# A change to a kernel

A Trainium2 kernel in raw Bass. Each change is traced through the code before it is run; then its result is given, and at the end why.

## The inputs

From the reference program:

~~~python
kernel_name = 'mk_cond_seq_d4_seqx_r4_bf9d7d'
~~~

The reference program's inputs, by name, type and shape:

~~~text
x: float32 [4, 512, 288]
cond_1152: float32 [4, 288]
L0_cond_w_adaln: float32 [288, 1728]
L0_cond_b_adaln: float32 [1728]
L0_cond_w_qkv: float32 [288, 864]
L0_cond_b_qkv: float32 [864]
L0_cond_w_proj: float32 [288, 288]
L0_cond_b_proj: float32 [288]
L0_cond_w_gate: float32 [288, 4]
L0_cond_w1: float32 [4, 288, 1152]
L0_cond_b1: float32 [4, 1152]
L0_cond_w2: float32 [4, 1152, 288]
L0_cond_b2: float32 [4, 288]
L1_cond_qkv_w: float32 [288, 864]
L1_cond_qkv_b: float32 [864]
L1_cond_out_w: float32 [288, 288]
L1_cond_out_b: float32 [288]
L1_cond_w1: float32 [288, 1152]
L1_cond_b1: float32 [1152]
L1_cond_w2: float32 [1152, 288]
L1_cond_b2: float32 [288]
L1_cond_ada_w: float32 [288, 1728]
L1_cond_ada_b: float32 [1728]
L2_cond_W_qkv: float32 [288, 864]
L2_cond_b_qkv: float32 [864]
L2_cond_W_proj: float32 [288, 288]
L2_cond_b_proj: float32 [288]
L2_cond_W_fc1: float32 [288, 1152]
L2_cond_b_fc1: float32 [1152]
L2_cond_W_fc2: float32 [1152, 288]
L2_cond_b_fc2: float32 [288]
L2_cond_W_ada: float32 [288, 1728]
L2_cond_b_ada: float32 [1728]
L3_cond_P: float32 [288, 64]
L3_cond_W: float32 [2016, 288]
L3_cond_b: float32 [2016]
~~~

## The kernel

This version passes the check below. Parts that the changes do not touch are left out, as marked.

~~~python
import concourse.bass as bass
from concourse import mybir
from contextlib import ExitStack
F32 = mybir.dt.float32
F32R = mybir.dt.float32r
U32 = mybir.dt.uint32
BF16 = mybir.dt.bfloat16
I32 = mybir.dt.int32
ALU = mybir.AluOpType
ACT = mybir.ActivationFunctionType
AX = mybir.AxisListType
ADD = bass.bass_isa.ReduceOp.add
B, N, C = 4, 512, 288
TOK = B * N
HEADS, HD = 16, 18
HID = 4 * C
EXPERTS = 4
LAYERS = 3
P = 128
TT = N // P
NT = TOK // P
KC = C // P
TAIL = C - KC * P
T3 = 3 * TAIL
TB = T3 + 2
HG = HEADS // 4
# ... lines 27 to 35 stand in the diff
LN_EPS = 1e-6
SCALE = float(HD) ** -0.5
# ... lines 38 to 63 left out
PARTS = 5
# ... lines 65 to 69 left out
PROJ_SLOTS = ((2, 6), (2, 7), (3, 0), (3, 1))
def build(nc, x, cond, layers, l3_P, l3_W, l3_b, out):
    ctx = ExitStack()
    with ctx:
        BASE = (nc.sbuf_base + 31) // 32 * 32
        top = [BASE]
        def at(name, shape, dt, offset):
            return nc.alloc_sbuf_tensor_at(name, shape, dt, offset=offset)
        def new(name, shape, dt):
            size = 2 if dt == BF16 else 4
            for n in shape[1:]:
                size *= n
            t = at(name, shape, dt, top[0])
            top[0] += (size + 31) // 32 * 32
            return t
# ... lines 85 to 89 left out
        XS = at("x_split", [P, B, 2, KC, N], F32R, xo)
# ... lines 91 to 104 stand in the diff
        L3J = at("l3_junk", [VP, C], F32, ra + 23040)
        UT0, UT1 = ra, ra + 22528
# ... lines 107 to 117 left out
        ET = at("e_t", [D3, C], F32, UT0 + 3200)
# ... lines 119 to 131 stand in the diff
        W2H = at("w2_hi", [P, HM, C], F32R, rb + 23040)
        W2L = at("w2_lo", [P, HM, C], F32R, rb + 33408)
        OH0 = at("o_hi0", [P, KC, N], F32R, rb + 40960)
        OL0 = at("o_lo0", [P, KC, N], F32R, rb + 45056)
# ... lines 136 to 157 left out
        WPH = new("wproj_hi", [P, KC, C], F32R)
        WPL = new("wproj_lo", [P, KC, C], F32R)
        WPT = new("wproj_tail", [TB, C], F32R)
# ... lines 161 to 193 left out
        CNT = small("chunks_ahead", [2, 4, EXPERTS])
# ... lines 195 to 205 left out
        MODC = new("mod_cols", [P, LAYERS, KC + 1, 4, B], F32)
        MV = new("ln_stats", [P, NT, 2], F32)
        BN6 = new("bn6", [P, TT, 6], F32)
        RST = new("rstd", [P, NT], F32)
# ... lines 210 to 218 stand in the diff
        WGR = new("wgate_raw", [P, KC + 1, EXPERTS], F32)
# ... lines 220 to 235 left out
        QC = new("qr_cols", [D3, 12], F32)
# ... lines 237 to 244 left out
        ZT = at("z_t", [D3, N], F32, ra + 22528)
        assert top[0] <= nc.sbuf_usable_end, (top[0], nc.sbuf_usable_end)
# ... lines 247 to 254 stand in the diff
        XTD = nc.dram_tensor("moe_rows_d", [TOK, C], F32, kind="Internal").ap()
        SLD = nc.dram_tensor("slot_tokens_d", [MOE_ROWS, 1], I32, kind="Internal").ap()
        YD = nc.dram_tensor("moe_out_d", [SLOT_ROWS, C], F32, kind="Internal").ap()
        def sem(name):
            return ctx.enter_context(nc.semaphore(name))
# ... lines 260 to 282 left out
        s_lo = sem("x_lo_made")
# ... lines 284 to 291 stand in the diff
        s_one = sem("ones_stored")
        s_or = sem("ones_row_loaded")
        s_ld = [sem(f"stacks_loaded{g}") for g in range(HG)]
        s_s = sem("scores_for_max")
# ... lines 296 to 302 stand in the diff
        s_ot = sem("o_t_copied")
# ... lines 304 to 379 left out
        s_zc = sem("last_z_copied")
# ... lines 381 to 387 stand in the diff
                return b if s == 0 else B + b
# ... lines 389 to 421 left out
        def qk_bank(l, b, m):
            return (0, 1, 3 if l == 2 and b == 0 else 7)[(QN * b + m) % 3]
# ... lines 424 to 432 stand in the diff
            return 16 * (4 + 8 * l)
# ... lines 434 to 437 left out
        def steps_beside(j):
            late = {0: 0, 1: 0, 2: 1, 3: 2, 4: 3, 5: 4, 6: 4, 7: 5}
            res = []
            for b in range(1, B):
                for k in range(O_STEPS):
                    at_ = HM * b - O_STEPS + k
                    if b == 1:
                        at_ = late.get(k, at_)
                    if at_ == j:
# ... lines 447 to 453 stand in the diff
            return [f for f, (a, _) in enumerate(SETS) if a == l]
        def steps_of(l):
            return UNITS * len(sets_of(l))
        def tile_pieces(j):
            t, m = divmod(j, HM)
            first, second = ((4, 6, 8), (5, 7)) if t == 0 else ((2, 5, 8), (4, 7))
# ... lines 460 to 501 left out
        def split_terms(H, L, T, XHi, XLo, XTa, wc, xc, tail):
            terms = []
            for c in range(KC):
                terms += [(H[:, c, wc], XHi[:, c, xc]), (L[:, c, wc], XHi[:, c, xc]), (H[:, c, wc], XLo[:, c, xc])]
            return terms + [(T[0:tail, wc], XTa[0:tail, xc])]
# ... lines 507 to 518 stand in the diff
        block = ctx.enter_context(nc.Block())
        @block.sync
        def _(sp):
            x_v = x.rearrange("b (t p) c -> b p t c", p=P)
            def load_k288(dst, w, bias, s):
                sp.dma_start(dst[:, 0:KC, :], w[0:KC * P, :].rearrange("(k p) n -> p k n", p=P)).then_inc(s, 16)
                for r in range(3):
                    sp.dma_start(dst[r * TAIL:(r + 1) * TAIL, KC, :], w[KC * P:C, :]).then_inc(s, 16)
                for r in range(2):
                    sp.dma_start(dst[T3 + r:T3 + r + 1, KC, :], bias.unsqueeze(0)).then_inc(s, 16)
            def load_ada(l, h):
                cols, s = slice(3 * C * h, 3 * C * (h + 1)), (s_ra, s_rb)[h]
                dst = ada(l)[h]
                sp.dma_start(dst[0:96, :, :], layers[l]["ada_w"][:, cols].rearrange("(k p) n -> p k n", p=96)).then_inc(s, 16)
# ... lines 533 to 559 left out
            def load_mods(l):
                sp.wait_ge(s_gd, mods_stored(l))
                with nc.allow_non_contiguous_dma("columns of the modulation"):
                    for h in range(2):
                        src = GD[l][3 * h:3 * h + 2]
                        dst = MODC[:, l, :, 2 * h:2 * h + 2, :].rearrange("p c v b -> p c (v b)")
# ... lines 566 to 680 left out
            with nc.allow_non_contiguous_dma("narrow gate weight"):
                sp.dma_start(WGR[:, 0:KC, :], wg[0:KC * P, :].rearrange("(k p) n -> p k n", p=P)).then_inc(s_wg, 16)
# ... lines 683 to 689 stand in the diff
                    sp.dma_start(SCD[:, 96 * k:96 * k + 96].rearrange("b p -> p b"), SC[0:96, k, :]).then_inc(s_scd, 16)
            for l in range(LAYERS):
# ... lines 692 to 723 stand in the diff
                    if l >= 1 and b == 0:
                        sp.wait_ge(*((s_cb, 2 * B) if l == 1 else (s_xr, NT * (sets_of(l - 1)[-1] + 1))))
                        load_gate(l, 1)
                    if l == 0 and b == 0:
# ... lines 728 to 743 stand in the diff
                f0 = first_set(l)
                def ffn_loads():
                    if l + 1 < LAYERS:
                        store_gates(l + 1)
                        sp.wait_ge(s_mod, l + 2)
                    else:
                        sp.wait_ge(s_wl, split_no["p", l] + 1)
                    load_w1(f0)
# ... lines 752 to 770 stand in the diff
                    load_mods(l + 1)
# ... lines 772 to 790 left out
        def _(gp):
# ... lines 792 to 805 left out
            half, mhalf, mone, nrm, sg, t_, w0, w_, rd = (QC[:, i:i + 1] for i in range(9))
# ... lines 807 to 812 left out
            def reflector(k):
                n, col = C - k, slice(k, k + 1)
# ... lines 815 to 841 left out
                step(gp.tensor_scalar(w_, w0, rd, QMN[:, col], ALU.mult, ALU.mult))
                settle()
                step(gp.tensor_tensor(QM1[:, 0, 0:C - k], pivot, w_.to_broadcast([D3, C - k]), ALU.mult))
# ... lines 845 to 854 stand in the diff
# ... lines 855 to 864 left out
# ... lines 865 to 871 stand in the diff
# ... lines 872 to 877 left out
            def scale_of_rows(b):
# ... lines 879 to 882 left out
                gp.tensor_tensor(RST[:, tiles], RST[:, tiles], MHF[:, :].to_broadcast([P, TT]), ALU.pow).then_inc(s_rs, 1)
# ... lines 884 to 895 left out
            def gather_rows(t):
# ... lines 897 to 904 left out
                for q in range(quarters(t)):
                    gp.indirect_dma_start(out=XROW[t % 2][:, q, 0:C], out_offset=None, in_=XTD[:, :],
                                          in_offset=bass.IndirectOffsetOnAxis(ap=TIX[t % 2][:, q:q + 1], axis=0)).then_inc(m_x[t % 2], 16)
            def gather(k, b):
# ... lines 909 to 915 left out
# ... lines 916 to 924 stand in the diff
# ... lines 925 to 948 left out
# ... lines 949 to 957 stand in the diff
        def _(act):
            def mod_row(g):
                if g == 0:
                    act.wait_ge(s_m0, 2)
                    act.activation(GATES[0:B, 0, :], psum[0:B, 4, 0:C], ACT.Copy).then_inc(s_gr, 1)
                    return
                act.wait_ge(s_mod, 1)
                for q in (0, 2):
                    rows = slice(32 * q, 32 * q + B)
                    act.activation(GATES[rows, 1, :], psum[rows, 4, 0:C], ACT.Copy).then_inc(s_gr, 1)
# ... lines 968 to 984 left out
            def split_hi_first(l, kind, i):
                f, (a, z) = first_set(l), FIRST_TILES[kind][i]
                if kind == "1":
                    cols = slice(P * a, P * z)
# ... lines 989 to 998 left out
            def split_hi_tile(kind, t, i):
                if kind == "1m":
                    act.wait_ge(m_ra[i], 96 * t)
                    cols = slice(3 * P * i, 3 * P * (i + 1))
# ... lines 1003 to 1113 left out
            def turned(l, s, b, chunks=range(KC + 1)):
                n = tn(l, s, b)
                for c in chunks:
# ... lines 1117 to 1120 left out
                    src = psum[0:rows, chunk_bank(n, c), :]
                    if s == 1:
                        act.wait_ge(s_pj, o_parts_free(l, b))
                        H, _, T = o_parts(l, b)
                        dst = H[:, c, :] if c < KC else T[0:T3, :]
                        act.activation(dst, src, ACT.Copy).then_inc(s_hi, 1)
                        continue
                    act.activation(FX[0:rows, c, :], src, ACT.Identity,
                                   bias=MODC[0:rows, l, c, s, b:b + 1], scale=MODC[0:rows, l, c, s + 1, b:b + 1]).then_inc(s_fx, 1)
# ... lines 1130 to 1139 stand in the diff
                for t in range(TT):
                    act.activation(y[:, t, :], y[:, t, :], ACT.Identity, scale=LG[:, TT * b + t, k:k + 1]).then_inc(s_yw, 1)
            def qk_parts(l, b):
                for m in range(QN):
# ... lines 1144 to 1152 left out
                    if m == QN - 1 and b < B - 1:
                        values(l, b, (0, 1))
                    act.wait_ge(s_qk, i + 1)
# ... lines 1156 to 1165 stand in the diff
                    values(l, b, (2, 3))
# ... lines 1167 to 1171 left out
            def values(l, b, tiles):
# ... lines 1173 to 1194 stand in the diff
                if l == 0:
# ... lines 1196 to 1211 left out
                else:
                    qk_parts(l, 0)
                    qk_parts(l, 1)
                qk_parts(l, 2)
# ... lines 1216 to 1227 stand in the diff
                f0, J = first_set(l), steps_of(l)
                split_hi_first(l, "1", 0)
                turned(l, 2, 0, (0, 1))
                o_t(l, B * HG - 1)
                split_hi_first(l, "1", 1)
                act.activation(SCT[:, 0, :], SCT[:, 1, :], ACT.Gelu_apprx_tanh)
                for j in range(J):
# ... lines 1235 to 1239 left out
                    act.activation(HF[:, i % 2, :], bk(i % 2), ACT.Gelu_apprx_tanh).then_inc(s_g, 1)
# ... lines 1241 to 1278 left out
        def _(pe):
            def products(dst, terms, stop=True):
                for n, (a, r) in enumerate(terms):
                    i = pe.matmul(dst, a, r, start=(n == 0), stop=(n == len(terms) - 1))
                return i
# ... lines 1284 to 1333 left out
            def qkv(l, b, beside=None):
                pe.wait_ge(s_lo, tn(l, 0, b) + 1)
                for m in range(QN):
# ... lines 1337 to 1349 left out
                    cols = slice(P * m, P * m + chunk(m))
                    products(psum[0:chunk(m), qk_bank(l, b, m), :], split_terms(WQH, WQL, WQT, XS[:, b, 0], XS[:, b, 1], XT[:, N * b:N * b + N],
                                                                             cols, slice(0, N), TB)).then_inc(s_qk, 1)
# ... lines 1353 to 1358 left out
                for t in range(TT):
                    i = NT * l + TT * b + t
# ... lines 1361 to 1368 stand in the diff
                if u < 0:
                    return
                if u == 0:
                    pe.wait_ge(s_fx, 3 * tn(l, 1, 0))
                    pe.wait_ge(s_ld[0], LOAD * (B * l + 1))
# ... lines 1374 to 1435 stand in the diff
                if t == 0:
                    pe.wait_ge(s_ot, 16 * l + 4 * (b + 1))
                if b == 1 and t == 0:
                    pe.wait_ge(s_e, 256 * (l + 1))
# ... lines 1440 to 1448 left out
            def proj(l, b, t):
# ... lines 1450 to 1457 left out
                terms = split_terms(WPH, WPL, WPT, *parts, slice(0, C), slice(P * t, P * t + P), TB)
# ... lines 1459 to 1709 left out
            def u_step(n):
# ... lines 1711 to 1733 left out
                else:
                    for c in range(KC + 1):
                        rows = P if c < KC else TAIL
                        dst = psum[0:rows, 3, B * D3 * c:B * D3 * (c + 1)] if c < KC else psum[0:rows, 2, 0:B * D3]
# ... lines 1738 to 1767 left out
            for l in range(LAYERS):
# ... lines 1769 to 1791 left out
# ... lines 1792 to 1811 stand in the diff
# ... lines 1812 to 1842 left out
        def _(dve):
            steps = [0]
            def link(i):
                i.then_inc(s_dv, 1)
                steps[0] += 1
                dve.wait_ge(s_dv, steps[0])
# ... lines 1849 to 1859 left out
            def mod_cols(l):
                dve.wait_ge(s_ml, 160 * l)
# ... lines 1862 to 1870 stand in the diff
                        L, rows = WQT[:, :], slice(2 * TAIL, T3 + 1)
                    dve.tensor_tensor(qkv_cols(L[rows], w, True), qkv_cols(raw[rows], w, False),
                                      qkv_cols(H[rows], w, True).bitcast(F32), ALU.subtract).then_inc(s_wl, 1)
            def split_lo(key, raw, H, L, T):
                n = split_no[key]
                dve.wait_ge(s_wsp, n + 1)
                if T is None:
                    dve.tensor_tensor(L[:, :, :], raw, H[:, :, :].bitcast(F32), ALU.subtract).then_inc(s_wl, 1)
                    return
                dve.tensor_tensor(L[:, :, :], raw[:, 0:KC, :], H[:, :, :].bitcast(F32), ALU.subtract)
                dve.tensor_tensor(T[2 * TAIL:T3 + 1, :], raw[2 * TAIL:T3 + 1, KC, :], T[2 * TAIL:T3 + 1, :].bitcast(F32), ALU.subtract).then_inc(s_wl, 1)
# ... lines 1882 to 1910 left out
            def low(l, s, b):
                n = tn(l, s, b)
                dve.wait_ge(s_hi, 3 * n + 2)
                H, L, T, cols = XS[:, b, 0], XS[:, b, 1], XT, slice(N * b, N * b + N)
# ... lines 1915 to 1917 left out
            def low_o(l, b, chunks):
                n = tn(l, 1, b)
                H, L, T = o_parts(l, b)
# ... lines 1921 to 1924 left out
                for c in chunks:
# ... lines 1926 to 1928 left out
                    else:
                        rows = slice(TAIL, 2 * TAIL)
                        i = dve.tensor_tensor(T[rows, :], psum[rows, chunk_bank(n, c), :], T[rows, :].bitcast(F32), ALU.subtract)
                    i.then_inc(s_fx, 1)
# ... lines 1933 to 1984 stand in the diff
                dve.wait_ge(s_to, i + count)
# ... lines 1986 to 1989 left out
                src = psum[:, bank:bank + count, :].rearrange("p t (h d) -> p t h d", d=32)
# ... lines 1991 to 1993 left out
                dve.tensor_tensor(rows, src[:, :, :, 0:HD], rc.unsqueeze(3).to_broadcast([P, count, HEADS, HD]), ALU.mult).then_inc(s_on, count)
# ... lines 1995 to 1997 left out
            def turned_o(l):
                n = tn(l, 1, 0)
                def hi(c):
                    rows = P if c < KC else T3
                    dve.wait_ge(s_tr, 3 * n + c + 1)
                    dst = OH0[:, c, :] if c < KC else OX0[0:T3, :]
# ... lines 2004 to 2009 left out
            def attn_add(l, b, tiles):
# ... lines 2011 to 2014 left out
                bank = proj_bank(l, b, tiles[0])
# ... lines 2016 to 2021 left out
            def first_to_ffn(l):
                o_rows(l, 0, (0, 1, 2, 3))
                turned_o(l)
                for tiles in ((0, 1), (2, 3)):
                    attn_add(l, 0, tiles)
                    stats(0, l, 2, tiles)
                if l == 0:
                    for t in range(TT):
                        i = dve.tensor_scalar(XMR[0][:, t, :], XR[:, t, :], MV[:, t, 0:1], RST[:, t:t + 1], ALU.subtract, ALU.mult)
                    i.then_inc(s_xm, 1)
                else:
                    normalise(l, 2, 0)
# ... lines 2034 to 2392 left out
            def expm_step(n):
# ... lines 2394 to 2428 left out
                else:
# ... lines 2430 to 2432 left out
                    if n == EXPM_STEPS - 1:
                        link(i)
                        for h in range(2):
                            half = slice(D3 * h, D3 * h + D3)
                            i = dve.tensor_tensor(ROT[:, 2 * h:2 * h + 2, :], RR[half, 0, :, :], ID8[half, 0:2, :], ALU.subtract)
                i.then_inc(s_pv, 1)
            def u_step(n):
# ... lines 2440 to 2462 left out
                elif n == 16:
                    i = dve.tensor_tensor(UTT[:, :], ET[:, :], psum[0:D3, 3, 0:C], ALU.subtract)
                else:
# ... lines 2466 to 2472 stand in the diff
            link(i)
# ... lines 2474 to 2480 stand in the diff
            dve.wait_ge(s_sce, 1)
# ... lines 2482 to 2493 left out
            for l in range(LAYERS):
# ... lines 2495 to 2536 left out
                else:
# ... lines 2538 to 2542 left out
                    ffn_take(sets_of(l - 1)[-1], B - 1)
# ... lines 2544 to 2559 stand in the diff
                f0, J = first_set(l), steps_of(l)
# ... lines 2561 to 2629 left out
~~~

## The check

Each version is built for the chip and then run in the instruction-level simulator with its race detector on. The run must end, and the outputs must be finite and agree with the reference within bounds. A version can fail by a data race, a semaphore race, a deadlock, NaN or inf, wrong values, a read of memory that it has not written, or a refusal by the build. The simulator fills memory that was never written with NaN and refuses most reads of bytes that still belong to an earlier tile. The race detector takes semaphore waits and drains, with what follows from them, as order. Queue order serves between TensorE's matmuls and transposes, except in the row-tile case below; on another engine it does not order a compute instruction's write after an earlier compute instruction's read, whatever the distance. It also counts as data races, when nothing orders them, two engines on one PSUM bank and 32-partition quadrant, reads included; two matmuls from different row tiles of one tiling mode into one bank and quadrant; and two Pool instructions in which different Q7 cores both read or both write the same 16 partitions, the cores being counted from each operand's start partition. A wait on an engine's compute instruction covers its earlier compute instructions. Most reads of SBUF or PSUM bytes last written under another tensor's name are refused, padding included.

## Change 1, to the kernel above

~~~diff
--- before.py
+++ after.py
@@ -27,9 +27,10 @@
 QKC = 2 * C
 QN = (QKC + P - 1) // P
 HM = HID // P
-STK = 6 * HD
+STK = 3 * HD
+VW = HD + 1
 MODW = 3 * C // 2
-PART_RUNS = [(0, 0, 3), (3, 1, 2), (5, 2, 1)]
+HALF = P // 2
 XNW = KC * P + T3
 SETS = [(1, 0), (2, 0)]
 UNITS = B * HM
@@ -91,14 +92,13 @@
         OT = at("o_t", [P, B * HG, N], F32, xo)
         XT = new("x_tail", [TB, TOK], F32R)
         ra = region(32768)
-        Q6 = at("q_stack", [STK + 1, HG, 4, N], BF16, ra)
-        K6 = at("k_stack", [STK + 1, HG, 4, N], BF16, ra + 16384)
+        Q6 = at("q_stack", [HALF + STK + 1, HG, 2, N], F32R, ra)
+        K6 = at("k_stack", [HALF + STK + 1, HG, 2, N], F32R, ra + 16384)
         XN = [at("x_norm0", [P, TT, XNW], F32, ra), at("x_norm1", [P, TT, XNW], F32, ra + 9728)]
         OH_ = at("o_hi", [P, KC, N], F32R, ra + 5632)
         FX = at("x_mod", [P, KC + 1, N], F32, ra + 16384)
         OL = at("o_lo", [P, KC, N], F32R, ra + 22528)
         OX = at("o_tail", [TB, N], F32R, ra + 26624)
-        QR = at("qk_r", [P, 2, N], F32, ra + 28672)
         HF = at("hid_f", [P, 2, N], F32, ra + 28672)
         L3W = at("l3_w", [VP, VT_, C], F32, ra)
         SCB = at("silu_c_all", [P, B, C], F32, ra + 18432)
@@ -119,13 +119,10 @@
         GG = at("u_rot", [P, KC + 1, B * D3], F32, UT0 + 4352)
         rb = region(59392)
         PE_ = at("probs", [P, TT, 4, N], F32, rb)
-        VST = at("v_stage", [P, HG, TT, 4, 32], F32, rb + 32768)
-        V = at("v", [P, NT, C], F32, rb + 40960)
         WQH = at("wqkv_hi", [P, KC, HID], F32R, rb)
         WQL = at("wqkv_lo", [P, KC, HID], F32R, rb + 13824)
         WQT = at("wqkv_tail", [TB, HID], F32R, rb + 9216)
-        PT = [at("qk_parts", [P, 3, 3, N], BF16, rb + 23040), at("qk_parts_more", [P, 2, 3, N], BF16, ra + 22528),
-              at("qk_parts_late", [P, 2, 3, N], BF16, ra + 9728)]
+        PT = at("qk_parts", [P, QN, 2, N], F32R, rb + 32768)
         W1H = at("w1_hi", [P, KC, HID], F32R, rb)
         W1L = at("w1_lo", [P, KC, HID], F32R, rb + 13824)
         W1T = at("w1_tail", [TB, HID], F32R, rb + 9216)
@@ -210,9 +207,9 @@
         RSH = new("minus_half_var", [P, TT], F32)
         RSQ = new("rstd_square", [P, TT], F32)
         RC = new("recip", [P, TT, HEADS], F32)
-        MX = new("minus_max", [P, 2, 32], BF16)
-        MXT = new("minus_max_t", [P, 2, 32], BF16)
-        ONE = new("ones_bf", [16, HG, P], BF16)
+        MX = new("minus_max", [P, 2, 32], F32R)
+        MXT = new("minus_max_t", [P, 2, 32], F32)
+        ONE = new("ones", [P, 32], F32)
         SC = new("silu_c", [97, 3, B], F32)
         SCT = new("silu_tmp", [96, 2, 3 * B], F32)
         IDN = new("ident", [P, P], F32)
@@ -247,8 +244,8 @@
         psum = ctx.enter_context(nc.psum_tensor("psum", [P, 8, 512], F32))
         def bk(i):
             return psum[:, i, :]
-        QKD = [nc.dram_tensor(f"qk_parts_d{l}", [3, B, QKC, N], BF16, kind="Internal").ap() for l in range(LAYERS)]
-        ONED = nc.dram_tensor("ones_d", [HG, 16, P], BF16, kind="Internal").ap()
+        QKD = [nc.dram_tensor(f"qk_parts_d{l}", [2, B, QKC, N], F32, kind="Internal").ap() for l in range(LAYERS)]
+        ONED = nc.dram_tensor("ones_d", [1, HG * 2 * N], F32, kind="Internal").ap()
         GD = [nc.dram_tensor(f"mods_d{l}", [6, B, C], F32, kind="Internal").ap() for l in range(LAYERS)]
         VD = nc.dram_tensor("skew_d", [B, SKEW], F32, kind="Internal").ap()
         SCD = nc.dram_tensor("silu_d", [B, C], F32, kind="Internal").ap()
@@ -284,8 +281,6 @@
         s_qk = sem("qk_products")
         s_p1 = sem("qk_part0")
         s_r1 = sem("qk_rest")
-        s_p2 = sem("qk_part1")
-        s_p3 = sem("qk_part2")
         s_pd = [sem(f"qk_parts_stored{i}") for i in range(PARTS)]
         s_vm = sem("v_products")
         s_v = sem("v_copied")
@@ -296,7 +291,6 @@
         s_mx = sem("row_max_made")
         s_mc = sem("row_max_turned")
         s_mr = [sem(f"row_max_placed{g}") for g in range(2)]
-        s_vs = sem("v_staged")
         s_st = sem("scores_t")
         s_e = sem("probs_made")
         s_av = sem("probs_used")
@@ -381,7 +375,7 @@
         s_zo = sem("last_products")
         s_fin = sem("last_added")
         s_out = sem("stored")
-        LOAD = 16 * 2 * len(PART_RUNS)
+        LOAD = 16 * 8
         MLP_COLS = 16 * (KC + 1)
         def tn(l, s, b):
             if l == 0:
@@ -424,9 +418,13 @@
         def chunk(m):
             return min(P, QKC - P * m)
         def part(i):
-            b, m = i // QN % B, i % QN
-            where = PT[0][:, m] if m < 3 else PT[1 if b < 2 else 2][:, m - 3]
-            return where[0:chunk(m)]
+            return PT[0:chunk(i % QN), i % QN]
+        def half(hf, n):
+            return slice(HALF * hf, HALF * hf + n)
+        def values_of(b, t):
+            return OT[:, HG * b:HG * b + HG, P * t:P * t + P].rearrange("p g (h d) -> p g h d", d=32)
+        def head(v):
+            return v % 2, v // 2 % 2
         def parts_in(l, b):
             return 16 * (B * l + b + 1)
         def mods_stored(l):
@@ -447,7 +445,7 @@
                         res.append((b, k))
             return res
         def score_bank(v):
-            return (4, 5, 7)[v % 3] if v < 15 else 5
+            return (4, 5, 7)[v % 3]
         def first_set(l):
             return l - 1
         def sets_of(l):
@@ -507,12 +505,12 @@
         def ada(l):
             return [ADA0, ADA[1]] if l == 0 else ADA
         QKV_CHUNKS = [(RAWQ[:, c, :], WQH[:, c, :]) for c in range(KC)] + [(RAWQ[0:TB, KC, :], WQT[:, :])]
-        def part2_on_pool(i):
-            return QN <= i < QN * B or QN * (B + 1) <= i < QN * 2 * B
         def qkv_cols(w, i, by_channel):
+            if i == 2 and by_channel:
+                return w[:, 2 * C:2 * C + HEADS * VW].rearrange("p (h d) -> p h d", d=VW)[:, :, 0:HD]
             cols = w[:, C * i:C * (i + 1)]
             if i == 2:
-                return cols
+                return cols.rearrange("p (h d) -> p h d", d=HD)
             if by_channel:
                 return cols.rearrange("p (g d h) -> p g d h", g=HG, h=4)
             return cols.rearrange("p (g h d) -> p g d h", g=HG, d=HD)
@@ -683,7 +681,7 @@
                 for r in range(2):
                     sp.dma_start(WGR[r * TAIL:(r + 1) * TAIL, KC, :], wg[KC * P:C, :]).then_inc(s_wg, 16)
             sp.wait_ge(s_cst, 2)
-            sp.dma_start(ONED.rearrange("g a p -> a g p"), ONE[:, :, :]).then_inc(s_one, 16)
+            sp.dma_start(ONED.rearrange("o (p n) -> (o p) n", p=P), ONE[:, :]).then_inc(s_one, 16)
             sp.wait_ge(s_sc, 2)
             with nc.allow_non_contiguous_dma("columns of the condition"):
                 for k in range(3):
@@ -692,32 +690,40 @@
                 if l + 1 < LAYERS:
                     sp.wait_ge(s_wl, split_no["q", l, 3 * (KC + 1) - 1] + 1)
                     load_ada(l + 1, 0)
-                def load_stacks(bb, g):
-                    for j, q, count in PART_RUNS:
-                        place = slice(HD * j, HD * (j + count))
-                        rows = [QKD[l][:, bass.ds(bb, 1), C * w + 4 * HD * g:C * w + 4 * HD * (g + 1), :].rearrange("a o (d h) t -> a (o d) (h t)", h=4) for w in range(2)]
-                        sp.dma_start(Q6[place, g, :, :].rearrange("p h t -> p (h t)"), rows[0][q:q + 1].to_broadcast([count, HD, 4 * N]).rearrange("a d n -> d a n")).then_inc(s_ld[g], 16)
-                        sp.dma_start(K6[place, g, :, :].rearrange("p h t -> p (h t)"), rows[1][0:count].rearrange("a d n -> d a n")).then_inc(s_ld[g], 16)
+                def load_stacks(i):
+                    b, g = divmod(i, HG)
+                    for hf in range(2):
+                        q, k = [QKD[l][:, b, C * w + 4 * HD * g:C * w + 4 * HD * (g + 1), :].rearrange("a (d f h) t -> f a d (h t)", f=2, h=2)[hf] for w in range(2)]
+                        twice, once = slice(HALF * hf, HALF * hf + 2 * HD), slice(HALF * hf + 2 * HD, HALF * hf + STK)
+                        Qg, Kg = [T[:, g].bitcast(F32).rearrange("p h t -> p (h t)") for T in (Q6, K6)]
+                        sp.dma_start(Qg[twice], q[0:1].to_broadcast([2, HD, 2 * N]).rearrange("a d n -> d a n")).then_inc(s_ld[g], 16)
+                        sp.dma_start(Kg[twice], k.rearrange("a d n -> d a n")).then_inc(s_ld[g], 16)
+                        sp.dma_start(Qg[once], q[1]).then_inc(s_ld[g], 16)
+                        sp.dma_start(Kg[once], k[0]).then_inc(s_ld[g], 16)
                 def parts_stored(b):
                     for i in range(PARTS):
                         sp.wait_ge(s_pd[i], parts_in(l, b))
-                ones = ONED.rearrange("g a p -> g (a p)").rearrange("(o g) (h n) -> o g h n", o=1, h=4)
+                def load_ones():
+                    for hf in range(2):
+                        row = slice(HALF * hf + STK, HALF * hf + STK + 1)
+                        sp.dma_start(K6[row].bitcast(F32).rearrange("o g h n -> o (g h n)"), ONED).then_inc(s_or, 16)
                 for b in range(B):
                     for m in range(QN):
                         i = QN * (B * l + b) + m
-                        sp.wait_ge(s_p3, i + 1)
+                        sp.wait_ge(s_r1, i + 1)
                         sp.dma_start(QKD[l][:, b, P * m:P * m + chunk(m), :].rearrange("a p t -> p a t"),
-                                     part(i)).then_inc(s_pd[m], 16)
+                                     part(i).bitcast(F32)).then_inc(s_pd[m], 16)
                         if (b, m) == (2, 0):
                             sp.wait_ge(s_one, 16)
                             sp.wait_ge(s_tr, 3 * tn(l, 1, 0))
                             sp.wait_ge(s_lo, tn(l, 1, 0))
                             parts_stored(0)
-                            load_stacks(0, 0)
-                        if (b, m) == (3, 0):
-                            parts_stored(1)
-                            sp.dma_start(K6[STK:STK + 1, 0:3, :, :], ones[:, 0:3]).then_inc(s_or, 16)
-                            load_stacks(0, 1)
+                            load_stacks(0)
+                        if (b, m) == (2, QN - 1):
+                            load_stacks(1)
+                        if (b, m) == (3, 1):
+                            load_ones()
+                            load_stacks(2)
                     if l == 0 and b == 2:
                         sp.wait_ge(s_wl, split_no["p", 0] + 1)
                         load_ada(1, 1)
@@ -728,16 +734,15 @@
                         sp.wait_ge(s_mod, 1)
                         load_k288(RAWP, layers[0]["out_w"], layers[0]["out_b"], s_rb)
                         store_gates(0)
-                def place_max(bb, g):
-                    sp.wait_ge(s_mc, 16 * l + 4 * bb + g + 1)
-                    row = Q6[STK:STK + 1, g, :, :].rearrange("o h n -> o (h n)").rearrange("o (r k p) -> o r k p", r=16, p=32)
+                def place_max(i):
+                    g = i % HG
+                    sp.wait_ge(s_mc, 16 * l + i + 1)
+                    row = Q6[STK:HALF + STK + 1:HALF, g].bitcast(F32).rearrange("f h t -> f (h t)").rearrange("f (r k p) -> f r k p", k=4, p=32)
                     for k in range(4):
                         sp.dma_start(row[:, :, k, :], MXT[32 * k:32 * k + 16, g % 2, :]).then_inc(s_mr[g % 2], 16)
                 parts_stored(B - 1)
-                load_stacks(0, 2)
-                sp.dma_start(K6[STK:STK + 1, 3:4, :, :], ones[:, 3:4]).then_inc(s_or, 16)
-                place_max(0, 0)
-                load_stacks(0, 3)
+                place_max(0)
+                load_stacks(3)
                 if l == 0:
                     load_gate(0, 0)
                     load_gate(0, 1)
@@ -752,19 +757,14 @@
                     if l + 1 < LAYERS:
                         sp.wait_ge(s_gd, mods_stored(l + 1))
                     load_w2(f0)
-                def attention_loads(bb, last, loaded=False):
-                    for g in range(HG):
-                        if not (last and g == 3):
-                            place_max(bb + (g + 1) // 4, (g + 1) % 4)
-                        if not (last and g >= 1) and not (g == 0 and loaded):
-                            sp.wait_ge(s_st, 256 * l + 16 * (4 * bb + g) + 1)
-                            load_stacks(bb + (g + 3) // 4, (g + 3) % 4)
-                        if last and g == 0:
-                            ffn_loads()
-                attention_loads(0, False, loaded=True)
-                with sp.Fori(1, B - 1) as bb:
-                    attention_loads(bb, False)
-                attention_loads(B - 1, True)
+                for i in range(B * HG):
+                    if i + 1 < B * HG:
+                        place_max(i + 1)
+                    if 1 <= i and i + 3 < B * HG:
+                        sp.wait_ge(s_st, 256 * l + 16 * i + 1)
+                        load_stacks(i + 3)
+                    if i == B * HG - HG:
+                        ffn_loads()
                 if l == 0:
                     load_mlp_cols()
                 if l + 1 < LAYERS:
@@ -845,10 +845,6 @@
                 settle()
                 step(gp.tensor_tensor(rows, rows, QM1[:, 0, 0:C - k], ALU.add))
                 settle()
-            def qk_part2(i):
-                gp.wait_ge(s_p2, i + 1)
-                r = slice(0, chunk(i % QN))
-                gp.tensor_tensor(part(i)[:, 2, :], QR[r, i % 2, :], part(i)[:, 1, :], ALU.subtract).then_inc(s_p3, 1)
             def scale_rows():
                 eye = IDN[0:D3, 0:D3].unsqueeze(1).to_broadcast([D3, 2, D3])
                 step(gp.affine_select(out=QX[:, 0, 0:D3], in_=QX[:, 0, 0:D3], compare_op=ALU.is_ge, fill=0.0, base=0,
@@ -865,7 +861,7 @@
                 settle()
                 gp.tensor_tensor(QX[:, 0, :], QX[:, 0, :], rd.to_broadcast([D3, C]), ALU.mult).then_inc(s_u, 1)
             def route_constants():
-                gp.wait_ge(s_vs, B * HG)
+                gp.wait_ge(s_pd[QN - 1], parts_in(0, B - 1))
                 gp.memset(ONES[:, :], 1.0).then_inc(s_cn, 1)
                 gp.memset(STRICT[:, :], 1.0).then_inc(s_cn, 1)
                 gp.wait_ge(s_cn, 2)
@@ -916,9 +912,6 @@
                 for t in range(TT):
                     gp.indirect_dma_start(out=YG[k, b][:, t, :], out_offset=None, in_=YD[0:first_row(READY[b]), :],
                                           in_offset=bass.IndirectOffsetOnAxis(ap=IDY[:, TT * b + t, k:k + 1], axis=0)).then_inc(s_gk[k][b], 16)
-            gp.wait_ge(s_p3, QN)
-            for i in range(QN, QN * B):
-                qk_part2(i)
             gp.wait_ge(s_pt, 1)
             def reflectors(a, z):
                 for k in range(a, z):
@@ -949,9 +942,6 @@
             for b in (1, 2, 3):
                 for k in range(2):
                     gather(k, b)
-            gp.wait_ge(s_p3, QN * (B + 1))
-            for i in range(QN * (B + 1), QN * 2 * B):
-                qk_part2(i)
             reflectors(PIVOTS[8], PIVOTS[9])
             scale_rows()
         @block.scalar
@@ -1130,10 +1120,6 @@
                     act.wait_ge(s_fx, 3 * n + c + 1)
                     dst = XS[:, b, 0, c, :] if c < KC else XT[0:T3, N * b:N * b + N]
                     act.activation(dst, FX[0:rows, c, :], ACT.Copy).then_inc(s_hi, 1)
-            def qk_part1(i):
-                act.wait_ge(s_r1, i + 1)
-                r = slice(0, chunk(i % QN))
-                act.activation(part(i)[:, 1, :], QR[r, i % 2, :], ACT.Copy).then_inc(s_p2, 1)
             def weigh(k, b):
                 act.wait_ge(s_gk[k][b], 16 * TT)
                 y = YG[k, b]
@@ -1156,10 +1142,7 @@
                     if i >= QN:
                         act.wait_ge(s_pd[m], parts_in(l, b - 1))
                     act.activation(part(i)[:, 0, :], psum[0:chunk(m), qk_bank(l, b, m), :], ACT.Copy).then_inc(s_p1, 1)
-                    if b >= 1 or m >= 1:
-                        qk_part1(i - 1)
                 if b == B - 1:
-                    qk_part1(i)
                     values(l, b, (0, 1))
                 if l == 1 and b == 0:
                     turned(l, 0, 1)
@@ -1173,22 +1156,20 @@
                 for t in tiles:
                     i = NT * l + TT * b + t
                     act.wait_ge(s_vm, i + 1)
-                    act.activation(V[:, TT * b + t, :], psum[:, 5 + i % 2, 0:C], ACT.Copy).then_inc(s_v, 1)
+                    src = psum[:, 5 + i % 2, 0:HEADS * VW].rearrange("p (g h d) -> p g h d", g=HG, d=VW)
+                    act.activation(values_of(b, t)[:, :, :, 0:VW], src, ACT.Copy).then_inc(s_v, 1)
             def o_t(l, i):
                 act.wait_ge(s_av, 64 * l + 4 * i + 4)
-                act.activation(OT[:, bass.ds(i, 1), :].rearrange("p o n -> p (o n)"), bk(6), ACT.Copy).then_inc(s_ot, 1)
-            def attention(l, bb, g, first=False):
-                i = 4 * bb + g
+                act.activation(OT[:, i, :], bk(6), ACT.Copy).then_inc(s_ot, 1)
+            def attention(l, i):
                 for v in range(16):
                     act.wait_ge(s_st, 256 * l + 16 * i + v + 1)
-                    if v % 4 == 0 and not first:
+                    if v % 4 == 0 and i >= 1:
                         act.wait_ge(s_av, 64 * l + 4 * i + v // 4 - 3)
-                    if v == 8 and first:
-                        for k in range(PARTS):
-                            act.wait_ge(s_pd[k], parts_in(l, B - 1))
-                    act.activation(PE_[:, v // 4, v % 4, :], psum[:, score_bank(v), :], ACT.Exp, scale=SCALE).then_inc(s_e, 1)
-                    if v == 8 and not first:
-                        o_t(l, 4 * bb + (g - 1))
+                    hf, pr = head(v)
+                    act.activation(PE_[:, v // 4, 2 * hf + pr, :], psum[:, score_bank(16 * i + v), :], ACT.Exp, scale=SCALE).then_inc(s_e, 1)
+                    if v == 8 and i >= 1:
+                        o_t(l, i - 1)
             act.wait_ge(s_in, 48)
             act.activation(SCT[:, 0, :], SC[0:96, :, :].rearrange("p k b -> p (k b)"), ACT.Exp, scale=-1.0).then_inc(s_sce, 1)
             for l in range(LAYERS):
@@ -1216,12 +1197,8 @@
                 qk_parts(l, 3)
                 if l + 1 < LAYERS:
                     mod_rows(l + 1)
-                attention(l, 0, 0, first=True)
-                with act.Fori(0, B - 1) as bb:
-                    for g in range(1, HG + 1):
-                        attention(l, bb, g)
-                for g in range(1, HG):
-                    attention(l, B - 1, g)
+                for i in range(B * HG):
+                    attention(l, i)
                 if l == 0:
                     moe()
                     continue
@@ -1361,8 +1338,8 @@
                     if i >= 2:
                         pe.wait_ge(s_v, i - 1)
                     terms = split_terms(WQH, WQL, WQT, XS[:, b, 0], XS[:, b, 1], XT[:, N * b:N * b + N],
-                                        slice(2 * C, 3 * C), slice(P * t, P * t + P), TB)
-                    products(psum[:, 5 + i % 2, 0:C], [(r, a) for a, r in terms]).then_inc(s_vm, 1)
+                                        slice(2 * C, 2 * C + HEADS * VW), slice(P * t, P * t + P), TB)
+                    products(psum[:, 5 + i % 2, 0:HEADS * VW], [(r, a) for a, r in terms]).then_inc(s_vm, 1)
                     if beside:
                         beside(QN + t)
             def early_scores(l, u):
@@ -1374,62 +1351,60 @@
                 need = 128 * l + u
                 if need > 0:
                     pe.wait_ge(s_mx, need)
-                for j in range(2):
-                    qt = 2 * (u % 2) + j
-                    mm = pe.matmul(psum[:, 2 + j, :], Q6[0:STK, 0, u // 2, P * qt:P * qt + P], K6[0:STK, 0, u // 2, :], start=True, stop=True)
+                pair_of_scores(0, u, 2)
+            def pair_of_scores(g, u, bank):
+                pr, qt = divmod(u, TT)
+                for hf in (1, 0):
+                    mm = pe.matmul(psum[:, bank + hf, :], Q6[half(hf, STK), g, pr, P * qt:P * qt + P], K6[half(hf, STK), g, pr, :], start=True, stop=True)
                 mm.then_inc(s_s, 1)
-            def scores(l, bb, g, u):
-                i = 4 * bb + g
+            def scores(l, i, u):
+                b, g = divmod(i, HG)
                 if u == 0:
-                    pe.wait_ge(s_ld[g], LOAD * B * l + LOAD * (bb + 1))
-                need = 128 * l + 8 * i + u - 1
-                if not isinstance(need, int) or need > 0:
-                    pe.wait_ge(s_mx, need)
-                for j in range(2):
-                    qt = 2 * (u % 2) + j
-                    mm = pe.matmul(psum[:, 2 * (u % 2) + j, :], Q6[0:STK, g, u // 2, P * qt:P * qt + P], K6[0:STK, g, u // 2, :], start=True, stop=True)
-                mm.then_inc(s_s, 1)
-            def scores_t(l, bb, g, v, first):
-                i = 4 * bb + g
-                if first and v == 0:
+                    pe.wait_ge(s_ld[g], LOAD * (B * l + b + 1))
+                pe.wait_ge(s_mx, 128 * l + 8 * i + u - 1)
+                pair_of_scores(g, u, 2 * (u % 2))
+            def scores_t(l, i, v):
+                b, g = divmod(i, HG)
+                if i == 0 and v == 0:
                     pe.wait_ge(s_or, 32 * (l + 1))
                 if v == 0:
-                    pe.wait_ge(s_mr[g % 2], 512 * l + 64 * (2 * bb + g // 2 + 1))
-                if not first or v >= 3:
-                    before = {0: -4, 1: -1, 2: -2, 15: 13}.get(v, v - 3)
-                    pe.wait_ge(s_e, 256 * l + 16 * i + before + 1)
-                kt, h = v // 4, v % 4
-                pe.matmul(psum[:, score_bank(v), :], K6[0:STK + 1, g % 4, h, P * kt:P * kt + P], Q6[0:STK + 1, g % 4, h, :], start=True, stop=True).then_inc(s_st, 1)
-            def use_probs(l, bb, g, kt, first):
-                i = 4 * bb + g
+                    pe.wait_ge(s_mr[g % 2], 64 * (8 * l + i // 2 + 1))
+                n = 16 * i + v
+                if n >= 3:
+                    pe.wait_ge(s_e, 256 * l + n - 2)
+                kt = v // 4
+                hf, pr = head(v)
+                rows = half(hf, STK + 1)
+                pe.matmul(psum[:, score_bank(n), :], K6[rows, g, pr, P * kt:P * kt + P], Q6[rows, g, pr, :], start=True, stop=True).then_inc(s_st, 1)
+            def use_probs(l, i, kt):
                 pe.wait_ge(s_e, 256 * l + 16 * i + 4 * kt + 4)
-                if kt == 0:
-                    pe.wait_ge(s_vs, 16 * l + i + 1)
-                    if not first:
-                        pe.wait_ge(s_ot, 16 * l + i)
+                if kt == 0 and i >= 1:
+                    pe.wait_ge(s_ot, 16 * l + i)
+                b, g = divmod(i, HG)
                 for h in range(4):
-                    mm = pe.matmul(psum[32 * h:32 * h + 32, 6, :], VST[:, g % 4, kt, h, :], PE_[:, kt, h, :],
+                    mm = pe.matmul(psum[32 * h:32 * h + VW, 6, :], values_of(b, kt)[:, g, h, 0:VW], PE_[:, kt, h, :],
                                    start=(kt == 0), stop=(kt == TT - 1))
                 mm.then_inc(s_av, 1)
-            def attention(l, bb, g, first=False, last=False):
+            def attention(l, i):
                 for u in range(8):
-                    scores_t(l, bb, g, 2 * u, first)
-                    if not (last and g >= 2):
-                        scores(l, bb + (g + 2) // 4, (g + 2) % 4, u)
-                    scores_t(l, bb, g, 2 * u + 1, first)
+                    scores_t(l, i, 2 * u)
+                    if i + 2 < B * HG:
+                        scores(l, i + 2, u)
+                    scores_t(l, i, 2 * u + 1)
                     if u in (5, 7):
-                        use_probs(l, bb, g, u // 2 - 2, first)
-                    elif u in (1, 3) and not first:
-                        use_probs(l, bb, g - 1, 2 + u // 2, first)
-                    if last and (g, u) == (2, 0):
+                        use_probs(l, i, u // 2 - 2)
+                    elif u in (1, 3) and i >= 1:
+                        use_probs(l, i - 1, 2 + u // 2)
+                    g = i - (B - 1) * HG
+                    if (g, u) == (2, 0):
                         pe.wait_ge(s_mx, 128 * (l + 1))
                         for t in range(TT):
                             turn_o(l, 0, t)
-                    if last and (g, u) == (2, 3):
+                    if (g, u) == (2, 3):
                         turn(l, 1, 0)
-                    if last and (g, u) in PROJ_SLOTS:
+                    if (g, u) in PROJ_SLOTS:
                         proj(l, 0, PROJ_SLOTS.index((g, u)))
-                    if last and (g, u) == (3, 7):
+                    if (g, u) == (3, 7):
                         turn_x(0) if l == 0 else turn(l, 2, 0)
             def turn_o(l, b, t):
                 i = NT * l + TT * b + t
@@ -1792,20 +1767,16 @@
                 qkv(l, 3, lambda n: early_scores(l, n - 1))
                 pe.wait_ge(s_r1, QN * B * (l + 1))
                 for u in range(8):
-                    scores(l, 0, 1, u)
+                    scores(l, 1, u)
                     if l + 1 < LAYERS and u == 1:
                         mod_rows(l + 1)
                 pe.wait_ge(s_v, NT * (l + 1))
                 if l + 1 < LAYERS:
                     pe.wait_ge(s_gr, rows_copied(l + 1))
-                attention(l, 0, 0, first=True)
-                with pe.Fori(0, B - 1) as bb:
-                    for g in range(1, HG + 1):
-                        attention(l, bb, g)
-                for g in range(1, HG):
-                    attention(l, B - 1, g, last=True)
+                for i in range(B * HG):
+                    attention(l, i)
                 for kt in (2, 3):
-                    use_probs(l, B - 1, HG - 1, kt, False)
+                    use_probs(l, B * HG - 1, kt)
                 if l == 0:
                     moe()
                     continue
@@ -1862,9 +1833,17 @@
                 for scale in (MODC[:, l, 0:KC, 1:4:2, :], MODC[0:T3, l, KC, 1:4:2, :]):
                     i = dve.tensor_scalar(scale, scale, 1.0, None, ALU.add)
                 i.then_inc(s_mc_, 1)
+            def ones_columns():
+                col = slice(2 * C + HD, 2 * C + HEADS * VW, VW)
+                for W in (WQH, WQL):
+                    dve.memset(W[:, :, col].bitcast(F32), 0.0)
+                dve.memset(WQT[0:T3, col].bitcast(F32), 0.0)
+                dve.memset(WQT[T3:TB, col].bitcast(F32), 0.5)
             def split_lo_qkv(l, w):
                 for n, (raw, H) in enumerate(QKV_CHUNKS):
                     dve.wait_ge(s_wsp, split_no["q", l, (KC + 1) * w + n] + 1)
+                    if (w, n) == (2, 0):
+                        ones_columns()
                     if n < KC:
                         L, rows = WQL[:, n, :], slice(0, P)
                     else:
@@ -1933,52 +1912,34 @@
                 if chunks[-1] == KC:
                     dve.wait_ge(s_fx, 3 * n + 3)
                     dve.sem_inc(s_lo, 1)
-            def qk_part2(i):
-                dve.wait_ge(s_p2, i + 1)
-                r = slice(0, chunk(i % QN))
-                dve.tensor_tensor(part(i)[:, 2, :], QR[r, i % 2, :], part(i)[:, 1, :], ALU.subtract).then_inc(s_p3, 1)
             def qkv(l, b, beside=None, early=False):
                 for m in range(QN):
                     i = QN * (B * l + b) + m
                     if beside:
                         beside(m)
                     if early and m >= 2:
-                        row_max(l, 0, 0, m - 2, 2)
+                        row_max(l, 0, m - 2, 2)
                     dve.wait_ge(s_p1, i + 1)
-                    if i >= 2:
-                        dve.wait_ge(s_p3, i - 1)
                     r = slice(0, chunk(m))
-                    dve.tensor_tensor(QR[r, i % 2, :], psum[r, qk_bank(l, b, m), :], part(i)[:, 0, :], ALU.subtract).then_inc(s_r1, 1)
-                    if (b >= 1 or m >= 1) and not part2_on_pool(i - 1):
-                        qk_part2(i - 1)
+                    dve.tensor_tensor(part(i)[:, 1, :], psum[r, qk_bank(l, b, m), :], part(i)[:, 0, :].bitcast(F32), ALU.subtract).then_inc(s_r1, 1)
                 if early:
-                    row_max(l, 0, 0, QN - 2, 2)
-                if b == B - 1 and not part2_on_pool(i):
-                    qk_part2(i)
-                if early:
-                    for u in range(QN - 1, 8):
-                        row_max(l, 0, 0, u, 2)
-            def row_max(l, bb, g, u, bank=None):
-                i = 4 * bb + g
+                    for u in range(QN - 2, 8):
+                        row_max(l, 0, u, 2)
+            def row_max(l, i, u, bank=None):
                 dve.wait_ge(s_s, 128 * l + 8 * i + u + 1)
                 o = 2 * (u % 2) if bank is None else bank
-                dve.tensor_reduce(MX[:, g % 2, 2 * u:2 * u + 2], psum[:, o:o + 2, :], AX.X, ALU.max, negate=True).then_inc(s_mx, 1)
-            def stage(l, bb, g):
-                i = 4 * bb + g
+                dve.tensor_reduce(MX[:, i % 2, u:u + 9:8], psum[:, o:o + 2, :], AX.X, ALU.max, negate=True).then_inc(s_mx, 1)
+            def turn_max(l, i):
                 dve.wait_ge(s_mx, 128 * l + 8 * (i + 1))
-                dve.transpose(MXT[:, g % 2, :], MX[:, g % 2, :]).then_inc(s_mc, 1)
-                src = V[:, bass.ds(TT * bb, TT), 4 * HD * g:4 * HD * (g + 1)].rearrange("p t (h d) -> p t h d", d=HD)
-                dst = VST[:, g, :, :, 0:HD]
-                dve.tensor_copy(dst, src).then_inc(s_vs, 1)
-            def attention(l, bb, last):
-                for g in range(HG):
-                    if not (last and g == 3):
-                        stage(l, bb + (g + 1) // 4, (g + 1) % 4)
-                    if last and g == 2:
-                        first_to_ffn(l)
+                dve.transpose(MXT[:, i % 2, :], MX[:, i % 2, :].bitcast(F32)).then_inc(s_mc, 1)
+            def attention(l, i):
+                if i + 1 < B * HG:
+                    turn_max(l, i + 1)
+                if i + 2 == B * HG:
+                    first_to_ffn(l)
+                if i + 2 < B * HG:
                     for u in range(8):
-                        if not (last and g >= 2):
-                            row_max(l, bb + (g + 2) // 4, (g + 2) % 4, u)
+                        row_max(l, i + 2, u)
             def o_rows(l, b, tiles):
                 n, count, bank = tn(l, 1, b), len(tiles), o_bank(l, b, tiles[0])
                 i = NT * l + TT * b + tiles[0]
@@ -2466,7 +2427,8 @@
                     dve.tensor_copy(GG[:, 0:KC, :], psum[:, 3, :].rearrange("p (c d) -> p c d", c=KC))
                     i = dve.tensor_copy(GG[0:TAIL, KC, :], psum[0:TAIL, 2, 0:B * D3])
                 i.then_inc(s_pv, 1)
-            dve.memset(ONE[:, :, :], 1.0)
+            dve.memset(ONE[:, :], 1.0)
+            dve.memset(bk(6), 0.0)
             link(dve.memset(LOWER[:, :, :], 0.0))
             for e in range(1, EXPERTS):
                 i = dve.memset(LOWER[:, e, 0:e], 1.0)
@@ -2474,7 +2436,7 @@
             dve.memset(UO[:, :, :], 0.0)
             for i in range(16):
                 dve.memset(RAMP[:, i:i + 1], float(N * i))
-            dve.memset(MX[:, :, :], 0.0)
+            dve.memset(MX[:, :, :].bitcast(F32), 0.0)
             dve.memset(WGR[2 * TAIL:T3, KC, :], 0.0)
             dve.memset(SC[96:97, :, :], 1.0)
             dve.memset(XT[T3:TB, :].bitcast(F32), 1.0).then_inc(s_cst, 1)
@@ -2544,16 +2506,12 @@
                     qkv(l, 0, last_batch)
                     qkv(l, 1, lambda m: normalise(l, 0, B - 1) if m == 0 else None)
                     qkv(l, 2, lambda m: low(l, 0, B - 1) if m == 2 else None)
-                link(dve.memset(VST[:, :, :, :, HD:32], 0.0))
-                link(dve.memset(VST[:, :, :, :, HD:HD + 1], 1.0))
                 qkv(l, 3, early=True)
-                dve.wait_ge(s_v, NT * (l + 1))
-                stage(l, 0, 0)
+                turn_max(l, 0)
                 for u in range(8):
-                    row_max(l, 0, 1, u)
-                with dve.Fori(0, B - 1) as bb:
-                    attention(l, bb, False)
-                attention(l, B - 1, True)
+                    row_max(l, 1, u)
+                for i in range(B * HG):
+                    attention(l, i)
                 if l == 0:
                     moe()
                     continue
~~~

### Trace

1. Hunks in order.
- Constants: STK 108→54, VW=19, HALF=64, PART_RUNS gone.
- SBUF: Q6/K6 become F32R [119,4,2,512]; QR, VST and V are removed; PT is [P,5,2,512] F32R at rb+32768. MX, MXT and ONE are retyped.
- DRAM: QKD and ONED become F32.
- Semaphores: s_p2, s_p3 and s_vs go; LOAD=128.
- Helpers: part, half, values_of, head, score_bank, qkv_cols.
- SP: ones, stacks and row maxima.
- Pool: part 2 goes; route_constants waits on s_pd.
- ACT: values go into OT; attention is unrolled.
- PE: scores are paired on two row halves; V has 304 columns.
- DVE: ones_columns, row_max, turn_max, and memset of bank 6.

2. Space. Q6 and K6 each take 4·2·2048=16384 bytes, so ra ends at 32768 as before. PT takes 5·4096=20480 bytes and ends at rb+53248, below 59392. ONE falls 1024→128 bytes and MX rises 128→256, as does MXT. Allocation shrinks.

3. Stack contents. Channel order in a group is `(d f h)`, offset 4d+2f+h. `[hf]` selects heads 2hf and 2hf+1. In `twice`, both DRAM views are `d a n`, so row 2d+a holds q0[d] and k_a[d]. `once` holds q1 and k0. The sum is q0k0+q0k1+q1k0. Each load issues 8 DMAs, and LOAD is 16·8. PE uses `PE_[:, kt, 2*hf+pr]` and V uses natural head order, so heads agree. Rows 55..63 are unwritten, but `half(hf, STK+1)` reads 0..54 and 64..118 only.

4. Row maxima. u=(pr,qt), and banks o and o+1 hold hf 0 and 1. `MX[:, i % 2, u:u + 9:8]` writes columns u and u+8; at u=7 they are 7 and 15. After the 32x32 transposes, row 32k+c holds token 32k+j for c=8hf+4pr+qt. The destination has f=2 and r=8, so (f,r) is c in the same order. Slice 54:119:64 gives partitions 54 and 118, stepping in dim 0. It has 2·8·32=512 elements against 16·32. Columns 16..31 of MX are memset before the transpose.

5. Is MXT overwritten while its DMA reads? turn_max(i+1) follows row_max(i+1,7), which waits on scores(i+1,7). PE issues that in attention(i-1), after scores_t(i-1,0) has waited on `s_mr`. The earlier same-parity DMA has therefore landed. Each parity gains 64 per unit and 512 per layer, matching `64 * (8 * l + i // 2 + 1)`. MX: row_max(i+2,0) waits on a score issued after scores_t(i,0), which follows placement i and hence transpose i. Closed.

6. Slot reuse. load_stacks(i+3) waits for scores_t(i,0), after all scores_t(i-1), the last users of slot (i+3)%4. Trips: i=1 loads 4, a middle i=6 loads 9, i=12 loads 15. Before the loop 0..3 are loaded. place_max(i) follows scores(i,7), issued in attention(i-2), after attention(i-4). SP at i=0 waits for turn_max(1), which needs scores(1) and load 1, issued at (2,4). At i=1 it needs scores(2), whose load is issued at (3,1). No cycle appears. `parts_stored(B - 1)` covers the DRAM rows of later batches.

7. Ones row. ONED has 4096 elements, equal to P·32 and to HG·2·N. Two DMAs give 32 per layer, as PE waits. load_ones writes all four K6 slots at (3,1), after the waits on s_tr and s_lo at (2,0), which retire XN and FX. QR, which once held slot 3's bytes, is gone.

8. Can V overwrite XS still in use? OT[:,4b:4b+4] is exactly the 8192 bytes of XS[:,b]. values_of(b,t) touches columns 128t..128t+127 of its four rows. QK products precede V products; V tile t reads just those columns. ACT waits `s_vm`, i+1, which covers earlier PE instructions. Tile t+1 uses other columns. Then o_t(i) overwrites OT[:,i], the values of unit i only, after s_av reaches 4i+4. All reads are under the name o_t. Closed.

9. Output bank 6. Matmuls now write 19 partitions per quadrant, while o_t reads all 128. Columns 304..511 of partitions 19..31 would be unwritten without `dve.memset(bk(6), 0.0)`; later V products put finite values in columns 0..303 there. Downstream, `src[:, :, :, 0:HD]` ignores those columns. V products in that bank need s_lo, a later DVE product, so the memset is ordered before them; any earlier bank-6 user is among the omitted lines.

10. Ones columns. They are 594,613,…,879, sixteen in all. WQH, WQL and tail rows 0..95 are zero; rows 96 and 97 are 0.5 against XT=1, so the product is 1. Low splits write `[:, :, 0:HD]` and spare these columns. memset follows s_wsp, which already orders the DVE's writes into this reused region, and precedes the w=2 s_wl increments. Its partition starts are 0 and 96. V width 304 fits one bank.

11. Row tiles. In scores, hf=0 always uses even banks and hf=1 odd banks, so one bank is not shared by concurrent halves. scores_t alternates halves in banks 4,5,7, but n waits s_e≥256l+n-2, exp n-3, the previous user of the bank. At n=3 that is exp 0; at n=100, exp 97; at n=255, exp 252. The first three follow waits on s_v, s_r1 and, where used, s_gr. The Trainium skill permits row tiles starting at 64.

12. PSUM and PE_ flow. scores(1,0) waits s_mx 7 and scores(1,1) waits 8, so early banks 2 and 3 are free. ACT waits s_av≥4(i-1)+kt+1 before refilling a PE_ quarter. PE uses quarters 2 and 3 of i-1 at u=1 and 3, so ACT advances. o_t(i-1) at v=8 needs only u=3, while use_probs(i,0) waits for it at u=5. No deadlock follows.

13. PT lifetime. ACT waits s_pd of the previous batch before reuse; DVE waits s_p1; the DMA waits s_r1, which implies both parts. PE_ ends at rb+32768, so the dropped s_pd wait at v=8 guards nothing. OH0 and OL0 overlap PT, but first_to_ffn follows place_max(0), which follows all stores.

14. Does Pool's wait on `s_pd[QN - 1]` alone suffice? It orders part 4, rb+49152..53248. Where ONES and STRICT lie is left out. OH0 and OL0 fill 40960..49152, so a place above them is consistent with the wait. No fault is shown. The bank used by the final turn at (3,7), beside exp 255 now in bank 4, is also left out.

15. Legality. part 0 and part 1 are written as F32R; the maxima are rounded by the F32R output and moved bit for bit; 1, 0 and 0.5 are exact. ACT's V copy has three free dims. Early row_max covers u=0,1,2 then 3..7, each once; PE emits u=0..7. The term dropped is low times low, the same split as the weight products.

16. No printed line shows a fault. The riskiest new access is V written over x_split, closed by `act.wait_ge(s_vm, i + 1)` and the matching column ranges. What remains open is the unseen location of the Pool constants and the final turn's banks. A pass is forecast.

Verdict before the run: it passes the check (chance of passing: 79 in 100).

### Result

The version passed the check. It also gave the right result on a Trainium2 chip.

## Why change 1 passed

A near version read memory that it had not written, or went out of bounds:

~~~text
RuntimeError: Attempt to read data for sbuf tensor o_t_51 (id: 8) accessed memory that's potentially conflicting with
  - x_split_50 (line 78, 
~~~

From that version to this one:

~~~diff
--- before.py
+++ after.py
@@ -1383,5 +1383,5 @@
                 b, g = divmod(i, HG)
                 for h in range(4):
-                    mm = pe.matmul(psum[32 * h:32 * h + 32, 6, :], values_of(b, kt)[:, g, h, :], PE_[:, kt, h, :],
+                    mm = pe.matmul(psum[32 * h:32 * h + VW, 6, :], values_of(b, kt)[:, g, h, 0:VW], PE_[:, kt, h, :],
                                    start=(kt == 0), stop=(kt == TT - 1))
                 mm.then_inc(s_av, 1)
@@ -2429,4 +2429,5 @@
                 i.then_inc(s_pv, 1)
             dve.memset(ONE[:, :], 1.0)
+            dve.memset(bk(6), 0.0)
             link(dve.memset(LOWER[:, :, :], 0.0))
             for e in range(1, EXPERTS):
~~~

The tightest place is the value operand, which now sits in bytes that `x_split` held. ACT writes 19 of each head's 32 columns: `act.activation(values_of(b, t)[:, :, :, 0:VW], src, ACT.Copy)`. Columns 19..31 keep bytes last written as `x_split`. The matmul stays right because it reads `values_of(b, kt)[:, g, h, 0:VW]`.

The near version read `values_of(b, kt)[:, g, h, :]`, all 32 columns. Its message names `o_t_51` conflicting with `x_split_50`. It does not name the instruction, but that wider read is the line that differs and fits. The rule comes from the check: most reads of bytes last written under another tensor's name are refused, padding included.

Narrowing the operand narrows the output to `psum[32 * h:32 * h + VW, 6, :]`, so these matmuls no longer write partitions 19..31 of each quadrant. `o_t` still copies all of `bk(6)`. The V products write only columns 0..303 of that bank, so `dve.memset(bk(6), 0.0)` supplies columns 304..511 on those partitions. The narrowed matmul without the memset is not run.

Timing holds too: `act.wait_ge(s_vm, i + 1)` lets the products finish reading the tile before its columns are overwritten.

The trace in hindsight. The forecast was right. Steps 8, 9 and 16 found the place. Step 8 proves the write order and ends on "All reads are under the name o_t", but never checks that the matmul reads only the 19 columns written; that width separates the near version. Step 9 does close the other half with the memset.

Step 3 is loosely worded in "PE uses `PE_[:, kt, 2*hf+pr]`": ACT writes `PE_[:, v // 4, 2 * hf + pr, :]`, and PE reads `PE_[:, kt, h, :]`. The slots are the same, with h equal to 2hf+pr, so the head order agrees as the step concludes.

Step 14 left the place of `ONES` and `STRICT` and the final turn's banks open on left-out lines. The pass shows no fault there in the simulator.

To carry over. When an operand moves into another tensor's old bytes with padded rows, compare the width written with the width each reader takes. If a matmul output is narrowed to match, check who writes the partitions and columns that a full-bank copy still reads.
